# A change to a kernel

A Trainium2 kernel in Tile for eight cores. Each change is traced through the code before it is run; then its result is given, and at the end why.

## The inputs

From the reference program:

~~~python
kernel_name = 'mk_prb_d2_jaxref_r8_4bf721'
~~~

The reference program's inputs, by name, type and shape, before any split over the cores:

~~~text
L0_attn_x: bfloat16 [2, 1024, 512]
L0_attn_Wqkv: bfloat16 [512, 384]
L0_attn_bqkv: bfloat16 [384]
L0_attn_Wo: bfloat16 [128, 512]
L0_attn_bo: bfloat16 [512]
L0_ffn_W_res: bfloat16 [16, 512]
L0_ffn_W_pre: bfloat16 [4, 512]
L0_ffn_W_post: bfloat16 [4, 512]
L0_ffn_H_res_base: bfloat16 [4, 4]
L0_ffn_H_pre_base: bfloat16 [4]
L0_ffn_H_post_base: bfloat16 [4]
L0_ffn_gate: bfloat16 [1]
L0_ffn_W_branch: bfloat16 [128, 128]
L1_attn_Wq: bfloat16 [4096, 512]
L1_attn_Wk_down: bfloat16 [256, 512]
L1_attn_Wv_down: bfloat16 [256, 512]
L1_attn_Wk_up: bfloat16 [1024, 256]
L1_attn_Wv_up: bfloat16 [1024, 256]
L1_attn_Wo: bfloat16 [512, 4096]
L1_ffn_weight: bfloat16 [512, 512]
L1_ffn_lora_A: bfloat16 [8, 512, 16]
L1_ffn_lora_B: bfloat16 [8, 16, 512]
L1_ffn_gw1: bfloat16 [32, 512]
L1_ffn_gb1: bfloat16 [32]
L1_ffn_ln_gamma: bfloat16 [32]
L1_ffn_ln_beta: bfloat16 [32]
L1_ffn_gw2: bfloat16 [8, 32]
L1_ffn_gb2: bfloat16 [8]
~~~

## The kernel

This version passes the check below.

~~~python
import contextlib
import ml_dtypes
import numpy as np
import concourse.bass as bass
from concourse import mybir
AL = mybir.AluOpType
AF = mybir.ActivationFunctionType
X = mybir.AxisListType.X
F32 = mybir.dt.float32
F16 = mybir.dt.float16
BF = mybir.dt.bfloat16
G8 = [list(range(8))]
ALL = ("core_a", "core_b", "hbm")
OUT_GROUPS = [(0, (0, 1, 2, 3)), (0, (4, 5, 6, 7)), (1, (7, 6, 5, 4)), (1, (3, 2)), (1, (1, 0))]
def input_shard_spec():
    return {
        "L0_attn_x": (None, ALL, None),
        "L1_attn_Wq": (ALL, None),
        "L1_attn_Wk_up": (ALL, None),
        "L1_attn_Wv_up": (ALL, None),
        "L1_attn_Wo": (None, ALL),
    }
def kernel(tc, ins, outs):
    nc = tc.nc
    V, A, G, PE, SP = nc.vector, nc.scalar, nc.gpsimd, nc.tensor, nc.sync
    out = outs[0]
    pid = SP.partition_id()
    eye = np.eye(128, dtype=np.float32)
    c_eye = nc.inline_tensor(eye, name="c_eye")
    c_idh = nc.inline_tensor(eye.astype(np.float16), name="c_idh")
    c_idb = nc.inline_tensor(eye.astype(ml_dtypes.bfloat16), name="c_idb")
    mask = np.zeros((128, 1024), np.float32)
    mask[:, 896:] = np.triu(np.full((128, 128), -1e30, np.float32), 1)
    c_mask = nc.inline_tensor(mask.astype(ml_dtypes.bfloat16), name="c_mask")
    c_sel = nc.inline_tensor(np.repeat(np.eye(8, dtype=np.float32)[:, None, :], 128, axis=1), name="c_sel")
    with tc.tile_pool(name="w", bufs=1) as wp, tc.tile_pool(name="wk", bufs=2) as wk, \
            tc.tile_pool(name="ps", bufs=1, space=bass.MemoryType.PSUM) as ps:
        def psS(shape, dt, name):
            return ps.tile(shape, dt, name=name, tag="S", bufs=2)
        def psT(shape, dt, name):
            return ps.tile(shape, dt, name=name, tag="T", bufs=2)
        def psO(shape, dt, name):
            return ps.tile(shape, dt, name=name, tag="O", bufs=1)
        def psR(shape, dt, name):
            return ps.tile(shape, dt, name=name, tag="R", bufs=1)
        xt = wp.tile([128, 2, 512], BF, name="xt")
        idb = wp.tile([128, 128], BF, name="idb")
        idh = wp.tile([128, 128], F16, name="idh")
        w24 = wp.tile([24, 512], BF, name="w24")
        b24 = wp.tile([128, 24], BF, name="b24")
        SP.dma_start(out=xt[:, 0, :], in_=ins["L0_attn_x"][0, :, :])
        A.dma_start(out=idb[:], in_=c_idb[:, :])
        SP.dma_start(out=xt[:, 1, :], in_=ins["L0_attn_x"][1, :, :])
        A.dma_start(out=w24[0:16, :], in_=ins["L0_ffn_W_res"][:, :])
        A.preload_act_table_set("natural_log_exp_and_others")
        SP.dma_start(out=w24[16:20, :], in_=ins["L0_ffn_W_pre"][:, :])
        SP.dma_start(out=w24[20:24, :], in_=ins["L0_ffn_W_post"][:, :])
        SP.dma_start(out=b24[:, 0:16], in_=ins["L0_ffn_H_res_base"][:, :].flatten().partition_broadcast(128))
        SP.dma_start(out=b24[:, 16:20], in_=ins["L0_ffn_H_pre_base"][:].partition_broadcast(128))
        SP.dma_start(out=b24[:, 20:24], in_=ins["L0_ffn_H_post_base"][:].partition_broadcast(128))
        SP.dma_start(out=idh[:], in_=c_idh[:, :])
        wqkv = wp.tile([128, 4, 384], BF, name="wqkv")
        SP.dma_start(out=wqkv[:], in_=ins["L0_attn_Wqkv"][:, :].rearrange("(c p) n -> p c n", p=128))
        bqkv = wp.tile([128, 3], BF, name="bqkv")
        SP.dma_start(out=bqkv[:], in_=ins["L0_attn_bqkv"][:].rearrange("(t p) -> p t", p=128))
        gate = wp.tile([128, 1], BF, name="gate")
        SP.dma_start(out=gate[:], in_=ins["L0_ffn_gate"][:].partition_broadcast(128))
        wbr = wp.tile([128, 128], BF, name="wbr")
        SP.dma_start(out=wbr[:], in_=ins["L0_ffn_W_branch"][:, :])
        wo0 = wp.tile([128, 512], BF, name="wo0")
        SP.dma_start(out=wo0[:], in_=ins["L0_attn_Wo"][:, :])
        bo0 = wp.tile([1, 512], BF, name="bo0")
        SP.dma_start(out=bo0[:], in_=ins["L0_attn_bo"][:].unsqueeze(0))
        ident = wp.tile([128, 128], F32, name="ident")
        SP.dma_start(out=ident[:], in_=c_eye[:, :])
        nat = wp.tile([128, 16, 512], BF, name="nat", tag="big1")
        wqn, won, wfn, wkdn, wvdn = nat[:, 0:4, :], nat[:, 4:8, :], nat[:, 8:12, :], nat[:, 12:14, :], nat[:, 14:16, :]
        SP.dma_start(out=wqn, in_=ins["L1_attn_Wq"][:, :].rearrange("(h p) n -> p h n", p=128))
        SP.dma_start(out=wkdn, in_=ins["L1_attn_Wk_down"][:, :].rearrange("(h p) n -> p h n", p=128))
        SP.dma_start(out=wvdn, in_=ins["L1_attn_Wv_down"][:, :].rearrange("(h p) n -> p h n", p=128))
        wkun = wp.tile([128, 256], BF, name="wkun")
        SP.dma_start(out=wkun[:], in_=ins["L1_attn_Wk_up"][:, :])
        wvun = wp.tile([128, 256], BF, name="wvun")
        SP.dma_start(out=wvun[:], in_=ins["L1_attn_Wv_up"][:, :])
        SP.dma_start(out=won, in_=ins["L1_attn_Wo"][:, :].rearrange("(h p) n -> p h n", p=128))
        SP.dma_start(out=wfn, in_=ins["L1_ffn_weight"][:, :].rearrange("(h p) n -> p h n", p=128))
        loA = wp.tile([128, 4, 8, 16], BF, name="loA")
        for cb in range(4):
            SP.dma_start(out=loA[:, cb, :, :], in_=ins["L1_ffn_lora_A"][:, cb * 128:(cb + 1) * 128, :].rearrange("e p r -> p e r"))
        loB = wp.tile([128, 512], BF, name="loB")
        SP.dma_start(out=loB[:], in_=ins["L1_ffn_lora_B"][:, :, :].rearrange("e r o -> (e r) o"))
        gw1n = wp.tile([32, 512], BF, name="gw1n")
        SP.dma_start(out=gw1n[:], in_=ins["L1_ffn_gw1"][:, :])
        gw2n = wp.tile([8, 32], BF, name="gw2n")
        SP.dma_start(out=gw2n[:], in_=ins["L1_ffn_gw2"][:, :])
        gv = wp.tile([128, 3, 32], BF, name="gv")
        for k, nm in enumerate(("gb1", "ln_gamma", "ln_beta")):
            SP.dma_start(out=gv[:, k, :], in_=ins["L1_ffn_" + nm][:].partition_broadcast(128))
        gb2 = wp.tile([128, 8], BF, name="gb2")
        SP.dma_start(out=gb2[:], in_=ins["L1_ffn_gb2"][:].partition_broadcast(128))
        maskb = wp.tile([128, 1024], BF, name="maskb")
        SP.dma_start(out=maskb[:], in_=c_mask[:, :])
        sel = wp.tile([128, 8], F32, name="sel")
        SP.dma_start(out=sel[:], in_=c_sel[bass.ds(pid, 1), :, :].rearrange("o p e -> (o p) e"))
        mhalf = wp.tile([128, 4], F32, name="mhalf")
        G.memset(mhalf[:], -0.5)
        EPSR = 1.1920929e-07
        epst = wp.tile([128, 2], F32, name="epst")
        G.memset(epst[:, 0:1], EPSR * 1e-5)
        G.memset(epst[:, 1:2], 1e-5)
        mone = wp.tile([128, 1], F32, name="mone")
        G.memset(mone[:], -1.0)
        oneb = wp.tile([128, 128], BF, name="oneb")
        G.memset(oneb[:], 1.0)
        def rsqrt(dst, src, tmp, scale, eps):
            A.activation(out=tmp, in_=src, func=AF.Ln, scale=scale, bias=eps)
            return A.activation(out=dst, in_=tmp, func=AF.Exp, scale=-0.5)
        Rk = [wp.tile([128, 2, 4, 5], F32, name="Rk%d" % k) for k in range(2)]
        Uk = [wp.tile([128, 2, 4, 5], F32, name="Uk%d" % k) for k in range(2)]
        Sk = [wp.tile([128, 2, 4, 5], F32, name="Sk%d" % k) for k in range(2)]
        for k in range(2):
            G.memset(Rk[k][:], 0.0)
            G.memset(Uk[k][:], 0.0)
        w24T = wp.tile([128, 4, 24], BF, name="w24T")
        ptw = psT([128, 4, 24], BF, "ptw")
        for cb in range(4):
            PE.transpose(out=ptw[:, cb, :], in_=w24[:, cb * 128:(cb + 1) * 128], identity=idb[:24, :24])
        V.tensor_copy(out=w24T[:], in_=ptw[:])
        xbT = wp.tile([128, 4, 2, 128], BF, name="xbT")
        for b in range(2):
            pt = psS([128, 4, 128], BF, "pt")
            for cb in range(4):
                PE.transpose(out=pt[:, cb, :], in_=xt[:, b, cb * 128:(cb + 1) * 128], identity=idb[:])
            A.copy(out=xbT[:, :, b, :], in_=pt[:])
        lps = psR([128, 2, 24], F32, "lps")
        lw = psO([128, 24], F32, "lw")
        for cb in range(4):
            PE.matmul(lw[:], lhsT=oneb[:], rhs=w24T[:, cb, :], start=(cb == 0), stop=(cb == 3))
        w1s = wp.tile([128, 24], F32, name="w1s")
        A.copy(out=w1s[:], in_=lw[:])
        for b in range(2):
            for cb in range(4):
                PE.matmul(lps[:, b, :], lhsT=xbT[:, cb, b, :], rhs=w24T[:, cb, :], start=(cb == 0), stop=(cb == 3))
        st0 = wp.tile([128, 2, 6], F32, name="st0")
        mv0 = wp.tile([128, 2, 2], F32, name="mv0")
        for b in range(2):
            V.bn_stats(out=st0[:, b, :], in_=xt[:, b, :])
            V.bn_aggr(out=mv0[:, b, :], in_=st0[:, b, :])
        ve0 = wp.tile([128, 2, 2], F32, name="ve0")
        rq0 = wp.tile([128, 2, 2], F32, name="rq0")
        nm0 = wp.tile([128, 2], F32, name="nm0")
        V.tensor_scalar(out=nm0[:], in0=mv0[:, :, 0], scalar1=-1.0, scalar2=None, op0=AL.mult)
        rsqrt(rq0[:, 0, :], mv0[:, :, 1], ve0[:, 0, :], 1.0 + EPSR, epst[:, 0:1])
        lc = wp.tile([128, 2, 24], F32, name="lc")
        lg = wp.tile([128, 2, 24], F32, name="lg")
        for b in range(2):
            V.scalar_tensor_tensor(out=lc[:, b, :], in0=w1s[:], scalar=nm0[:, b:b + 1], in1=lps[:, b, :], op0=AL.mult, op1=AL.add)
        for b in range(2):
            V.scalar_tensor_tensor(out=lg[:, b, :], in0=lc[:, b, :], scalar=rq0[:, 0, b:b + 1], in1=b24[:], op0=AL.mult, op1=AL.add)
        rm = wp.tile([128, 2, 4], F32, name="rm")
        V.tensor_reduce(out=rm[:], in_=lg[:, :, 0:16].rearrange("p b (i j) -> p b i j", i=4), axis=X, op=AL.max)
        Zc = wp.tile([128, 2, 4, 4], F32, name="Zc")
        V.tensor_tensor(out=Zc[:], in0=lg[:, :, 0:16].rearrange("p b (i j) -> p b i j", i=4),
                        in1=rm[:].unsqueeze(3).to_broadcast([128, 2, 4, 4]), op=AL.subtract)
        cm = wp.tile([128, 2, 4], F32, name="cm")
        V.tensor_reduce(out=cm[:], in_=Zc[:].rearrange("p b i j -> p b j i"), axis=X, op=AL.max)
        Zd = wp.tile([128, 2, 4, 4], F32, name="Zd")
        V.tensor_tensor(out=Zd[:], in0=Zc[:], in1=cm[:].unsqueeze(2).to_broadcast([128, 2, 4, 4]), op=AL.subtract)
        Zr = [wp.tile([128, 2, 4, 4], F32, name="Zr%d" % k) for k in range(2)]
        V.tensor_scalar(out=Zr[0][:], in0=Zd[:], scalar1=-6.0, scalar2=None, op0=AL.max)
        ZT = Zr[0][:].rearrange("p b i j -> p b j i")
        V.tensor_tensor(out=Zd[:, :, :, 0:3], in0=Zr[0][:, :, :, 0:3], in1=Zr[0][:, :, :, 1:4], op=AL.subtract)
        V.tensor_tensor(out=Zr[1][:, :, :, 0:3], in0=ZT[:, :, :, 0:3], in1=ZT[:, :, :, 1:4], op=AL.subtract)
        A.activation(out=Uk[0][:, :, :, 0:4], in_=cm[:].unsqueeze(2).to_broadcast([128, 2, 4, 4]), func=AF.Exp, scale=10.0)
        A.activation(out=Rk[0][:, :, :, 4], in_=Zr[0][:, :, :, 3], func=AF.Exp, scale=10.0)
        A.activation(out=Rk[0][:, :, :, 1:4], in_=Zd[:, :, :, 0:3], func=AF.Exp, scale=10.0)
        A.activation(out=Rk[1][:, :, :, 4], in_=ZT[:, :, :, 3], func=AF.Exp, scale=10.0)
        sk_ready = A.activation(out=Rk[1][:, :, :, 1:4], in_=Zr[1][:, :, :, 0:3], func=AF.Exp, scale=10.0)
        KT = wp.tile([128, 2, 4, 4], F32, name="KT")
        A.activation(out=KT[:], in_=ZT, func=AF.Exp, scale=10.0)
        gsig = wp.tile([128, 1], F32, name="gsig")
        g1 = wp.tile([128, 1], F32, name="g1")
        Pk = wp.tile([128, 2, 4, 4], F32, name="Pk")
        Pg = wp.tile([128, 2, 4, 4], F32, name="Pg")
        Sk_last = [None]
        marks = {}
        pdr = wp.tile([128, 2, 512], BF, name="pdr", tag="sh4")
        G.memset(pdr[:], 0.0)
        def half(k):
            for b in range(2):
                V.tensor_tensor_scan(out=Sk[k][:, b, :, :].rearrange("p r m -> p (r m)"), data0=Rk[k][:, b, :, :].rearrange("p r m -> p (r m)"),
                                     data1=Uk[k][:, b, :, :].rearrange("p r m -> p (r m)"), initial=0.0, op0=AL.mult, op1=AL.add)
            for b in range(2):
                Sk_last[0] = V.reciprocal(out=Uk[1 - k][:, b, :, 0:4], in_=Sk[k][:, b, :, 4].unsqueeze(1).to_broadcast([128, 4, 4]))
        with tc.issue_after(sk_ready.ins):
            rsqrt(rq0[:, 1, :], mv0[:, :, 1], ve0[:, 1, :], 1.0, epst[:, 1:2])
        with tc.high_priority():
            for it in range(50):
                half(0)
                half(1)
                marks[it] = Sk_last[0].ins
                if it in (43, 47):
                    V.tensor_copy(out=pdr[:, it // 47, 0:1], in_=Uk[0][:, 0, 0, 0:1])
        xh = wp.tile([128, 2, 512], F16, name="xh")
        nmr0 = wp.tile([128, 2], F32, name="nmr0")
        G.tensor_tensor(out=nmr0[:], in0=nm0[:], in1=rq0[:, 1, :], op=AL.mult)
        xhT = wp.tile([128, 4, 2, 128], F16, name="xhT", tag="sh5")
        for b in range(2):
            with tc.issue_after(sk_ready.ins):
                A.activation(out=xh[:, b, :], in_=xt[:, b, :], func=AF.Identity, scale=rq0[:, 1, b:b + 1], bias=nmr0[:, b:b + 1])
            pt = psT([128, 4, 128], F16, "pt")
            for cb in range(4):
                PE.transpose(out=pt[:, cb, :], in_=xh[:, b, cb * 128:(cb + 1) * 128], identity=idh[:])
            A.copy(out=xhT[:, :, b, :], in_=pt[:])
        ge = wp.tile([128, 1], F32, name="ge")
        gneg = wp.tile([128, 1], F32, name="gneg")
        gab = wp.tile([128, 2], F32, name="gab")
        G.tensor_scalar(out=gab[:, 0:1], in0=gate[:], scalar1=0.0, scalar2=None, op0=AL.min)
        G.tensor_scalar(out=ge[:], in0=gate[:], scalar1=-1.0, scalar2=None, op0=AL.mult)
        G.tensor_scalar(out=gneg[:], in0=ge[:], scalar1=0.0, scalar2=None, op0=AL.min)
        G.tensor_tensor(out=gab[:, 1:2], in0=gab[:, 0:1], in1=gneg[:], op=AL.add)
        gex = wp.tile([128, 3], F32, name="gex")
        with tc.issue_after(sk_ready.ins):
            A.activation(out=gex[:, 0:2], in_=gab[:], func=AF.Exp)
            G.tensor_scalar(out=gex[:, 1:2], in0=gex[:, 1:2], scalar1=1.0, scalar2=None, op0=AL.add)
            A.activation(out=gex[:, 2:3], in_=gneg[:], func=AF.Exp)
            G.tensor_tensor(out=gex[:, 1:2], in0=gex[:, 1:2], in1=mone[:], op=AL.pow)
            G.tensor_tensor(out=gsig[:], in0=gex[:, 0:1], in1=gex[:, 1:2], op=AL.mult)
            G.tensor_tensor(out=g1[:], in0=gex[:, 2:3], in1=gex[:, 1:2], op=AL.mult)
            hl = lg[:, :, 16:24].rearrange("p b (k n) -> p b k n", k=2)
            hx = wp.tile([128, 2, 2], F32, name="hx")
            V.tensor_reduce(out=hx[:], in_=hl, axis=X, op=AL.max)
            hd = wp.tile([128, 2, 2, 4], F32, name="hd")
            G.tensor_tensor(out=hd[:], in0=hl, in1=hx[:].unsqueeze(3).to_broadcast([128, 2, 2, 4]), op=AL.subtract)
            he = wp.tile([128, 2, 2, 4], F32, name="he")
            A.activation(out=he[:], in_=hd[:], func=AF.Exp)
            hs = wp.tile([128, 2, 2, 2], F32, name="hs")
            G.tensor_tensor(out=hs[:], in0=he[:, :, :, 0:2], in1=he[:, :, :, 2:4], op=AL.add)
            G.tensor_tensor(out=hs[:, :, :, 0], in0=hs[:, :, :, 0], in1=hs[:, :, :, 1], op=AL.add)
            G.tensor_tensor(out=hs[:, :, :, 1], in0=hs[:, :, :, 0], in1=mone[:].unsqueeze(2).to_broadcast([128, 2, 2]), op=AL.pow)
            hp = wp.tile([128, 2, 2, 4], F32, name="hp")
            G.tensor_tensor(out=hp[:], in0=he[:], in1=hs[:, :, :, 1].unsqueeze(3).to_broadcast([128, 2, 2, 4]), op=AL.mult)
        bq = wp.tile([128, 3], F32, name="bq")
        G.tensor_copy(out=bq[:], in_=bqkv[:])
        kv = wp.tile([128, 2, 2, 128], F16, name="kv")
        q0 = wp.tile([128, 2, 128], F16, name="q0")
        for which, dst in ((0, q0[:]), (1, kv[:, 0, :, :])):
            pq = psT([128, 2, 128], F32, "pq")
            for cb in range(4):
                PE.matmul(pq[:], lhsT=wqkv[:, cb, which * 128:(which + 1) * 128], rhs=xhT[:, cb, :, :],
                          start=(cb == 0), stop=(cb == 3))
            A.activation(out=dst, in_=pq[:], func=AF.Identity, bias=bq[:, which:which + 1])
        for b in range(2):
            pq = psT([128, 128], F32, "pq")
            for cb in range(4):
                PE.matmul(pq[:], lhsT=xhT[:, cb, b, :], rhs=wqkv[:, cb, 256:384], start=(cb == 0), stop=(cb == 3))
            A.copy(out=kv[:, 1, b, :], in_=pq[:])
        kvg = wp.tile([128, 8, 2, 2, 128], F16, name="kvg", tag="big3")
        with tc.collective(replica_groups=G8, shared_outs=[kvg[:]], sems=1) as cx:
            inc = cx.remote_dma_broadcast_einops(kvg[:].rearrange("p r a b t -> p r (a b t)"),
                                                 kv[:].rearrange("p a b t -> p (a b t)"),
                                                 remote_sem=cx.sems[0], repeat="R p f -> S p R f")
            cx.wait_inc(cx.sems[0], inc, acquire=[kvg[:]])
        isq = float(1.0 / np.sqrt(128.0))
        x1p = [psR([128, 512], F32, "x1p0"), psO([128, 512], F32, "x1p1")]
        dgp = wp.tile([128, 2, 2, 4, 128], F16, name="dgp", tag="sh3")
        dgg = wp.tile([128, 128], F16, name="dgg")
        G.tensor_tensor(out=dgg[:], in0=idh[:], in1=g1[:].to_broadcast([128, 128]), op=AL.mult)
        for b in range(2):
            for k in range(2):
                G.tensor_tensor(out=dgp[:, b, k, :, :], in0=idh[:].unsqueeze(1).to_broadcast([128, 4, 128]),
                                in1=hp[:, b, k, :].unsqueeze(2).to_broadcast([128, 4, 128]), op=AL.mult)
        for b in range(2):
            PE.matmul(x1p[b][:], lhsT=idb[:], rhs=xt[:, b, :], start=True, stop=False)
            PE.matmul(x1p[b][:], lhsT=oneb[0:1, :], rhs=bo0[:], start=False, stop=False)
            PE.matmul(x1p[b][:], lhsT=dgg[:], rhs=xh[:, b, :], start=False, stop=False)
        for b in range(2):
            s0 = psS([128, 1024], F32, "S")
            for hh in range(2):
                PE.matmul(s0[:, hh * 512:(hh + 1) * 512], lhsT=q0[:, b, :], rhs=kvg[:, hh * 4:hh * 4 + 4, 0, b, :],
                          start=True, stop=True)
            nm = wk.tile([128, 1], F32, name="nm0")
            sb = wk.tile([128, 1024], BF, name="sb0", bufs=3, tag="sm")
            A.copy(out=sb[:], in_=s0[:])
            with tc.issue_after(marks[22 + 8 * b]):
                V.tensor_tensor(out=sb[:, 0:512], in0=sb[:, 0:512], in1=sb[:, 512:1024], op=AL.max)
                V.tensor_tensor(out=sb[:, 0:256], in0=sb[:, 0:256], in1=sb[:, 256:512], op=AL.max)
                V.tensor_tensor(out=sb[:, 0:128], in0=sb[:, 0:128], in1=sb[:, 128:256], op=AL.max)
                V.tensor_reduce(out=nm[:], in_=sb[:, 0:128], axis=X, op=AL.max, negate=True)
            nms = wk.tile([128, 1], F32, name="nms0")
            G.tensor_scalar(out=nms[:], in0=nm[:], scalar1=isq, scalar2=None, op0=AL.mult)
            p0 = wk.tile([128, 1024], F16, name="p0")
            l0 = wk.tile([128, 1], F32, name="l0")
            A.activation(out=p0[:], in_=s0[:], func=AF.Exp, scale=isq, bias=nms[:], accum_out=l0[:])
            li = wk.tile([128, 1], F32, name="li0")
            G.tensor_tensor(out=li[:], in0=l0[:], in1=mone[:], op=AL.pow)
            dg = wk.tile([128, 128], F16, name="dg0")
            G.tensor_tensor(out=dg[:], in0=idh[:], in1=li[:].to_broadcast([128, 128]), op=AL.mult)
            o0 = psS([128, 128], F32, "o0")
            for kt in range(8):
                if kt % 4 == 0:
                    pp = psT([128, 4, 128], F32, "pp")
                PE.matmul(pp[:, kt % 4, :], lhsT=p0[:, kt * 128:(kt + 1) * 128], rhs=dg[:], start=True, stop=True)
                if kt % 4 == 3:
                    ppT = wk.tile([128, 4, 128], F16, name="ppT")
                    A.copy(out=ppT[:], in_=pp[:])
                    for k2 in range(4):
                        kk = kt - 3 + k2
                        PE.matmul(o0[:], lhsT=kvg[:, kk, 1, b, :], rhs=ppT[:, k2, :], start=(kk == 0), stop=(kk == 7))
            oT = wk.tile([128, 128], F16, name="oT0")
            A.activation(out=oT[:], in_=o0[:], func=AF.Identity, bias=bq[:, 2:3])
            PE.matmul(x1p[b][:], lhsT=oT[:], rhs=wo0[:], start=False, stop=False)
            px = psT([128, 128], F32, "px")
            for n in range(4):
                PE.matmul(px[:], lhsT=xh[:, b, n * 128:(n + 1) * 128], rhs=dgp[:, b, 0, n, :], start=(n == 0), stop=(n == 3))
            xpT = wk.tile([128, 128], F16, name="xpT")
            A.copy(out=xpT[:], in_=px[:])
            py = psT([128, 128], F32, "px")
            PE.matmul(py[:], lhsT=xpT[:], rhs=wbr[:], start=True, stop=True)
            yb = wk.tile([128, 128], F16, name="yb")
            A.copy(out=yb[:], in_=py[:])
            for n in range(4):
                PE.matmul(x1p[b][:, n * 128:(n + 1) * 128], lhsT=dgp[:, b, 1, n, :], rhs=yb[:], start=False, stop=False)
        wqT = wp.tile([128, 4, 4, 128], BF, name="wqT")
        woT = wp.tile([128, 4, 512], BF, name="woT")
        wdT = wp.tile([128, 4, 8, 2, 32], BF, name="wdT")
        wkuT = wp.tile([128, 2, 128], BF, name="wkuT")
        wvuT = wp.tile([128, 2, 128], BF, name="wvuT")
        wfT = wp.tile([128, 4, 512], BF, name="wfT")
        gw1T = wp.tile([128, 4, 32], BF, name="gw1T")
        gw2T = wp.tile([32, 8], F32, name="gw2T")
        def tr4(name):
            return psT([128, 4, 128], BF, "ptw")
        for kv_, src in ((0, wkdn), (1, wvdn)):
            for r in range(2):
                p4 = tr4("d")
                for cb in range(4):
                    PE.transpose(out=p4[:, cb, :], in_=src[:, r, cb * 128:(cb + 1) * 128], identity=idb[:])
                A.copy(out=wdT[:, :, 4 * r:4 * r + 4, kv_, :], in_=p4[:].rearrange("p c (h l) -> p c h l", h=4))
        for h in range(4):
            p4 = tr4("q")
            for cb in range(4):
                PE.transpose(out=p4[:, cb, :], in_=wqn[:, h, cb * 128:(cb + 1) * 128], identity=idb[:])
            A.copy(out=wqT[:, :, h, :], in_=p4[:])
        p4 = tr4("u")
        for jj in range(2):
            PE.transpose(out=p4[:, jj, :], in_=wkun[:, jj * 128:(jj + 1) * 128], identity=idb[:])
            PE.transpose(out=p4[:, 2 + jj, :], in_=wvun[:, jj * 128:(jj + 1) * 128], identity=idb[:])
        A.copy(out=wkuT[:], in_=p4[:, 0:2, :])
        A.copy(out=wvuT[:], in_=p4[:, 2:4, :])
        for ob in range(4):
            p4 = tr4("f")
            for cb in range(4):
                PE.transpose(out=p4[:, cb, :], in_=wfn[:, ob, cb * 128:(cb + 1) * 128], identity=idb[:])
            A.copy(out=wfT[:, :, ob * 128:(ob + 1) * 128], in_=p4[:])
        for ob in range(4):
            p4 = tr4("o")
            for h in range(4):
                PE.transpose(out=p4[:, h, :], in_=won[:, ob, h * 128:(h + 1) * 128], identity=idb[:])
            A.copy(out=woT[:, :, ob * 128:(ob + 1) * 128], in_=p4[:])
        p4 = psT([128, 4, 32], BF, "ptw")
        for cb in range(4):
            PE.transpose(out=p4[:, cb, :], in_=gw1n[:, cb * 128:(cb + 1) * 128], identity=idb[:32, :32])
        A.copy(out=gw1T[:], in_=p4[:])
        p4 = psT([32, 8], BF, "ptw")
        PE.transpose(out=p4[:], in_=gw2n[:], identity=idb[:8, :8])
        A.copy(out=gw2T[:], in_=p4[:])
        for b in range(2):
            V.scalar_tensor_tensor(out=Pk[:, b, :, :], in0=KT[:, b, :, :], scalar=gsig[:], in1=Uk[1][:, b, :, 0:4], op0=AL.mult, op1=AL.mult)
        for b in range(2):
            V.tensor_tensor(out=Pg[:, b, :, :], in0=Pk[:, b, :, :], in1=Uk[0][:, b, 0, 0:4].unsqueeze(2).to_broadcast([128, 4, 4]), op=AL.mult)
        x1 = wp.tile([128, 2, 512], F32, name="x1", tag="sh2")
        dgr = wp.tile([128, 2, 4, 4, 128], F16, name="dgr", tag="big2")
        st = wp.tile([128, 2, 6], F32, name="ln1_st")
        mv = wp.tile([128, 2, 2], F32, name="ln1_mv")
        rs = wp.tile([128, 2], F32, name="ln1_rs")
        ve = wp.tile([128, 2], F32, name="ln1_ve")
        x16 = wp.tile([128, 2, 512], F16, name="x16")
        xn32 = wp.tile([128, 2, 512], F32, name="xn32", tag="sh0")
        xnT16 = [wp.tile([128, 4, 128], F16, name="xnT16%d" % b) for b in range(2)]
        xnT32 = wp.tile([128, 2, 2, 4, 128], F16, name="xnT32", tag="sh1")
        xg = [wp.tile([128, 8, 4, 128], F16, name="xg%d" % b) for b in range(2)]
        latS = [wp.tile([128, 16, 4, 8], F16, name="latS%d" % b) for b in range(2)]
        LT = [wp.tile([128, 128, 4, 8], F16, name="LT%d" % b, tag="big%d" % (3 + b)) for b in range(2)]
        cnt = wp.tile([128, 16], F32, name="cnt")
        cntg = wp.tile([128, 8, 16], F32, name="cntg")
        dgs = wp.tile([128, 2, 128], F16, name="dgs")
        QT = wp.tile([128, 4, 2, 1024], F16, name="QT", tag="big1")
        def project_q(b, hf, h):
            pq = psT([128, 512], F32, "pp")
            for cb in range(4):
                last = PE.matmul(pq[:], lhsT=wqT[:, cb, h, :], rhs=xg[b][:, hf * 4:hf * 4 + 4, cb, :], start=(cb == 0), stop=(cb == 3))
            A.activation(out=QT[:, h, b, hf * 512:(hf + 1) * 512], in_=pq[:], func=AF.Copy, scale=isq)
            return last
        kvt = {}
        def kv_tiles():
            KVt = wp.tile([128, 2, 2, 1024], F16, name="KVt", tag="big2")
            kvt["k"] = KVt[:, 0, :, :]
            kvt["v"] = KVt[:, 1, :, :].rearrange("p b (h d) -> p b h d", h=8)
        def project_k(b, hf):
            pk = psT([128, 512], F32, "pp")
            for jj in range(2):
                last = PE.matmul(pk[:], lhsT=wkuT[:, jj, :], rhs=LT[b][:, :, jj, hf * 4:hf * 4 + 4].rearrange("p a h -> p h a"),
                          start=(jj == 0), stop=(jj == 1))
            V.tensor_copy(out=kvt["k"][:, b, hf * 512:(hf + 1) * 512], in_=pk[:])
            return last
        def project_v(b, hf):
            pv = psT([128, 4, 128], F32, "pp")
            for h4 in range(4):
                for jj in range(2):
                    last = PE.matmul(pv[:, h4, :], lhsT=LT[b][:, :, 2 + jj, hf * 4 + h4], rhs=wvuT[:, jj, :], start=(jj == 0), stop=(jj == 1))
            V.tensor_copy(out=kvt["v"][:, b, hf * 4:hf * 4 + 4, :], in_=pv[:])
            return last
        pd = psS([128, 512], F32, "pd")
        for k in range(2):
            for _ in range((12, 8)[k]):
                PE.matmul(pd[:], lhsT=idb[:], rhs=pdr[:, k, :], start=True, stop=True)
        with tc.collective(replica_groups=G8, shared_outs=[xg[0][:], xg[1][:], LT[0][:], LT[1][:], cntg[:]], sems=5) as cx:
            def gather(k, dst, src, tile_):
                inc = cx.remote_dma_broadcast_einops(dst, src, remote_sem=cx.sems[k], repeat="R p f -> S p R f")
                cx.wait_inc(cx.sems[k], inc, acquire=[tile_])
            def normT(b):
                pt = psT([128, 4, 128], F32, "pt")
                for cb in range(4):
                    PE.matmul(pt[:, cb, :], lhsT=x16[:, b, cb * 128:(cb + 1) * 128], rhs=dgs[:, b, :], start=True, stop=True)
                evac = A.copy(out=xnT16[b][:], in_=pt[:])
                gather(b, xg[b][:].rearrange("p r c t -> p r (c t)"), xnT16[b][:].rearrange("p c t -> p (c t)"), xg[b][:])
                return evac
            for b in range(2):
                for i in range(4):
                    for j in range(4):
                        k = i * 4 + j
                        if k % 4 == 2 or k == (1, 15)[b]:
                            A.activation(out=dgr[:, b, i, j, :], in_=idh[:], func=AF.Copy, scale=Pg[:, b, j, i:i + 1])
                        elif k % 4 == 1 or (k % 4 == 3 and b == 1):
                            G.tensor_tensor(out=dgr[:, b, i, j, :], in0=idh[:], in1=Pg[:, b, j, i:i + 1].to_broadcast([128, 128]), op=AL.mult)
                        else:
                            V.tensor_scalar(out=dgr[:, b, i, j, :], in0=idh[:], scalar1=Pg[:, b, j, i:i + 1], scalar2=None, op0=AL.mult)
                for i in range(4):
                    for j in range(4):
                        PE.matmul(x1p[b][:, i * 128:(i + 1) * 128], lhsT=dgr[:, b, i, j, :], rhs=xh[:, b, j * 128:(j + 1) * 128],
                                  start=False, stop=(i == 3 and j == 3))
                with tc.high_priority():
                    V.bn_stats(out=st[:, b, :], in_=x1p[b][:])
                    V.bn_aggr(out=mv[:, b, :], in_=st[:, b, :])
                    x16_op = V.tensor_scalar(out=x16[:, b, :], in0=x1p[b][:], scalar1=mv[:, b, 0:1], scalar2=None, op0=AL.subtract)
                with tc.issue_after(evac0.ins) if b == 1 else contextlib.nullcontext():
                    rs_last = rsqrt(rs[:, b:b + 1], mv[:, b, 1:2], ve[:, b:b + 1], 1.0, epst[:, 1:2])
                    dgs_op = A.activation(out=dgs[:, b, :], in_=idh[:], func=AF.Copy, scale=rs[:, b:b + 1])
                with tc.high_priority():
                    V.tensor_scalar(out=xn32[:, b, :], in0=x1p[b][:], scalar1=mv[:, b, 0:1], scalar2=rs[:, b:b + 1],
                                    op0=AL.subtract, op1=AL.mult)
                if b == 0:
                    evac0 = normT(0)
            def latents(b):
                pl = psS([128, 8, 16, 4], F32, "pl")
                xv = xnT16[b][:].rearrange("p c (x jj jp) -> p c jp x jj", jj=4, jp=2)
                for hk in range(8):
                    for cb in range(4):
                        for jp in range(2):
                            PE.matmul(pl[64 * jp:64 * jp + 64, hk, :, :], lhsT=wdT[:, cb, hk, :, :].rearrange("p k l -> p (k l)"),
                                      rhs=xv[:, cb, jp, :, :], start=(cb == 0), stop=(cb == 3))
                A.copy(out=latS[b][:].rearrange("p x j h -> p h x j"), in_=pl[:])
                gather(2 + b, LT[b][:].rearrange("p (r x) j h -> p r (x j h)", r=8), latS[b][:].rearrange("p x j h -> p (x j h)"), LT[b][:])
            latents(0)
            normT(1)
            for b in range(2):
                pt = psT([128, 4, 128], F32, "pt")
                for cb in range(4):
                    PE.transpose(out=pt[:, cb, :], in_=xn32[:, b, cb * 128:(cb + 1) * 128], identity=ident[:])
                xt_last = A.copy(out=xnT32[:, b, 0, :, :], in_=pt[:])
                V.tensor_tensor(out=xnT32[:, b, 1, :, :], in0=pt[:], in1=xnT32[:, b, 0, :, :], op=AL.subtract)
            for b in range(2):
                with tc.issue_after(xt_last.ins):
                    A.copy(out=x1[:, b, :], in_=x1p[b][:])
            with tc.high_priority():
                oh = wp.tile([128, 2, 2, 8], F32, name="oh")
                tg = wp.tile([128, 2, 2], F32, name="tg")
                ph = psS([128, 2, 32], F32, "ph")
                for b in range(2):
                    for w in range(2):
                        for cb in range(4):
                            PE.matmul(ph[:, b, :], lhsT=xnT32[:, b, w, cb, :], rhs=gw1T[:, cb, :], start=(w == 0 and cb == 0), stop=(w == 1 and cb == 3))
                hh = wp.tile([128, 2, 32], F32, name="hh")
                V.tensor_tensor(out=hh[:], in0=ph[:], in1=gv[:, 0, :].unsqueeze(1).to_broadcast([128, 2, 32]), op=AL.add)
                hst = wp.tile([128, 2, 6], F32, name="hst")
                hmv = wp.tile([128, 2, 2], F32, name="hmv")
                hrs = wp.tile([128, 2], F32, name="hrs")
                for b in range(2):
                    V.bn_stats(out=hst[:, b, :], in_=hh[:, b, :])
                    V.bn_aggr(out=hmv[:, b, :], in_=hst[:, b, :])
                hve = wp.tile([128, 2], F32, name="hve")
                rsqrt(hrs[:], hmv[:, :, 1], hve[:], 1.0, epst[:, 1:2])
                for b in range(2):
                    V.tensor_scalar(out=hh[:, b, :], in0=hh[:, b, :], scalar1=hmv[:, b, 0:1], scalar2=hrs[:, b:b + 1], op0=AL.subtract, op1=AL.mult)
                V.tensor_tensor(out=hh[:], in0=hh[:], in1=gv[:, 1, :].unsqueeze(1).to_broadcast([128, 2, 32]), op=AL.mult)
                V.tensor_tensor(out=hh[:], in0=hh[:], in1=gv[:, 2, :].unsqueeze(1).to_broadcast([128, 2, 32]), op=AL.add)
                V.tensor_scalar(out=hh[:], in0=hh[:], scalar1=0.0, scalar2=None, op0=AL.max)
            for h in range(4):
                project_q(0, 0, h)
            latents(1)
            kv_tiles()
            k_last = project_k(0, 0)
            v_last = project_v(0, 0)
            with tc.high_priority():
                phT = psR([32, 2, 128], F32, "ph")
                for b in range(2):
                    with tc.issue_after(k_last.ins):
                        PE.transpose(out=phT[:, b, :], in_=hh[:, b, :], identity=ident[:])
                hT = wp.tile([32, 2, 128], F32, name="hT")
                V.tensor_copy(out=hT[:], in_=phT[:])
                pg = psR([128, 2, 8], F32, "ph")
                for b in range(2):
                    with tc.issue_after(v_last.ins):
                        PE.matmul(pg[:, b, :], lhsT=hT[:, b, :], rhs=gw2T[:], start=True, stop=True)
                gt = wp.tile([128, 2, 8], F32, name="gt")
                V.tensor_tensor(out=gt[:], in0=pg[:], in1=gb2[:].unsqueeze(1).to_broadcast([128, 2, 8]), op=AL.add)
                m8 = wp.tile([128, 2, 8], F32, name="m8")
                for b in range(2):
                    V.max(out=m8[:, b, :], in_=gt[:, b, :])
                for b in range(2):
                    V.tensor_tensor(out=oh[:, b, :, :], in0=gt[:, b, :].unsqueeze(1).to_broadcast([128, 2, 8]),
                                    in1=m8[:, b, 0:2].unsqueeze(2).to_broadcast([128, 2, 8]), op=AL.is_equal)
                dm = wp.tile([128, 2], F32, name="dm")
                V.tensor_tensor(out=dm[:], in0=m8[:, :, 1], in1=m8[:, :, 0], op=AL.subtract)
                ed = wp.tile([128, 2], F32, name="ed")
                A.activation(out=ed[:], in_=dm[:], func=AF.Exp)
                V.tensor_scalar(out=dm[:], in0=ed[:], scalar1=1.0, scalar2=None, op0=AL.add)
                V.reciprocal(out=tg[:, :, 0], in_=dm[:])
                V.tensor_tensor(out=tg[:, :, 1], in0=tg[:, :, 0], in1=ed[:], op=AL.mult)
                ones = wp.tile([128, 128], F32, name="ones")
                G.memset(ones[:], 1.0)
                pc = psR([128, 16], F32, "ph")
                for b in range(2):
                    PE.matmul(pc[:], lhsT=ones[:], rhs=oh[:, b, :, :].rearrange("p k e -> p (k e)"), start=(b == 0), stop=(b == 1))
                V.tensor_copy(out=cnt[:], in_=pc[:])
                gather(4, cntg[:], cnt[:], cntg[:])
        call = wp.tile([128, 16], F32, name="call")
        V.tensor_reduce(out=call[:], in_=cntg[:].rearrange("p r e -> p e r"), axis=X, op=AL.add)
        V.tensor_scalar(out=call[:], in0=call[:], scalar1=768.0, scalar2=0.0625, op0=AL.is_le, op1=AL.mult)
        resid = wp.tile([128, 2, 512], F32, name="resid")
        rd = wp.tile([128, 768], F16, name="rd", tag="sh5")
        resid16 = rd[:, 0:512]
        dsel = rd[:, 512:768].rearrange("p (k q) -> p k q", k=2)
        def ffn(b):
            wk0 = wk.tile([128, 2, 8], F32, name="wk0")
            for k in range(2):
                V.scalar_tensor_tensor(out=wk0[:, k, :], in0=oh[:, b, k, :], scalar=tg[:, b, k:k + 1],
                                       in1=call[:, k * 8:(k + 1) * 8], op0=AL.mult, op1=AL.mult)
            we = wk.tile([128, 8], F32, name="we")
            V.tensor_tensor(out=we[:], in0=wk0[:, 0, :], in1=wk0[:, 1, :], op=AL.add)
            pa = psR([128, 8, 16], F32, "pa")
            for cb in range(4):
                PE.matmul(pa[:], lhsT=xnT16[b][:, cb, :], rhs=loA[:, cb, :, :], start=(cb == 0), stop=(cb == 3))
            tm = wk.tile([128, 8, 16], F16, name="tm")
            V.tensor_tensor(out=tm[:], in0=pa[:], in1=we[:].unsqueeze(2).to_broadcast([128, 8, 16]), op=AL.mult)
            ptm = psR([128, 128], F16, "pa")
            PE.transpose(out=ptm[:], in_=tm[:].rearrange("p e r -> p (e r)"), identity=idh[:])
            tmT = wk.tile([128, 128], F16, name="tmT")
            A.copy(out=tmT[:], in_=ptm[:])
            pf = psR([128, 512], F32, "pa")
            for cb in range(4):
                PE.matmul(pf[:], lhsT=xnT16[b][:, cb, :], rhs=wfT[:, cb, :], start=(cb == 0), stop=False)
            PE.matmul(pf[:], lhsT=tmT[:], rhs=loB[:], start=False, stop=True)
            V.tensor_tensor(out=resid[:, b, :], in0=pf[:], in1=x1[:, b, :], op=AL.add)
            if b == 1:
                G.tensor_copy(out=resid16, in_=resid[:, 1, :])
                for k in (14, 15):
                    t = TILES[k][3]
                    G.tensor_tensor(out=dsel[:, k - 14, :], in0=idh[:], in1=sel[:, t:t + 1].to_broadcast([128, 128]), op=AL.mult)
        def units(b, hf):
            return [lambda h=h: project_q(b, hf, h) for h in range(4)] + [lambda: project_k(b, hf), lambda: project_v(b, hf)]
        TILES = [(g, gi, b, t) for g, (b, tiles) in enumerate(OUT_GROUPS) for gi, t in enumerate(tiles)]
        NT = len(TILES)
        state = {"ev": 0}
        parts = {}
        Ps, invs, invBs = {}, {}, {}
        def score_units(k):
            g, gi, b, t = TILES[k]
            n = (t + 1) * 128
            P = Ps[k] = wk.tile([128, 4, n], F16, name="P", **({"tag": "Pq%d" % k, "bufs": 1} if k in (13, 15) else {"tag": "P"}))
            nmx = wk.tile([128, 4], F32, name="nmx")
            ls = wk.tile([128, 4], F32, name="ls")
            inv = invs[k] = wk.tile([128, 4], F16, name="inv", bufs=4)
            hstep = 1 if n > 512 else 2
            def unit(h0):
                s = psS([128, 1024], F32, "S")
                for hx_ in range(hstep):
                    h = h0 + hx_
                    o = hx_ * 512
                    for c0 in range(0, n, 512):
                        c1 = min(n, c0 + 512)
                        PE.matmul(s[:, o + c0:o + c1], lhsT=QT[:, h, b, t * 128:(t + 1) * 128], rhs=kvt["k"][:, b, c0:c1], start=True, stop=True)
                for hx_ in range(hstep):
                    h = h0 + hx_
                    o = hx_ * 512
                    sm = wk.tile([128, 1024], F32, name="sm", bufs=3)
                    V.tensor_tensor_reduce(out=sm[:, 0:n], in0=s[:, o:o + n], in1=maskb[:, 1024 - n:1024], scale=-1.0, scalar=3.0e38,
                                           op0=AL.add, op1=AL.min, accum_out=nmx[:, h:h + 1])
                    A.activation(out=P[:, h, :], in_=sm[:, 0:n], func=AF.Exp, bias=nmx[:, h:h + 1], scale=-1.0, accum_out=ls[:, h:h + 1])
                if h0 + hstep == 4:
                    with nc.allow_low_precision("softmax weights"):
                        V.reciprocal(out=inv[:], in_=ls[:])
                    if 3 <= k < 12:
                        scr = tc.dram_tile([128, 4], F16, name="scr%d" % k)
                        SP.dma_start(out=scr, in_=inv[:])
                        invBs[k] = wk.tile([128, 128, 4], F16, name="invD")
                        SP.dma_start(out=invBs[k][:].rearrange("p q h -> p (q h)"), in_=scr.flatten().partition_broadcast(128))
            return [lambda h0=h0: unit(h0) for h0 in range(0, 4, hstep)]
        def value_units(k):
            g, gi, b, t = TILES[k]
            P, inv = Ps.pop(k), invs.pop(k)
            po = {}
            PTs = {}
            chunks = [list(range(c, min(c + 2, t + 1))) for c in range(0, t + 1, 2)]
            def trans(c):
                kts = chunks[c]
                pp = psT([128, 2, 512], F16, "pp")
                for j, kt in enumerate(kts):
                    for h in range(4):
                        PE.transpose(out=pp[:, j, h * 128:(h + 1) * 128], in_=P[:, h, kt * 128:(kt + 1) * 128], identity=idh[:])
                PT = PTs[c] = wk.tile([128, 2, 512], F16, name="PT", bufs=3)
                state["ev"] += 1
                m = len(kts)
                if state["ev"] % 2 == 0 and k < 15:
                    A.copy(out=PT[:, 0:m, :], in_=pp[:, 0:m, :])
                else:
                    V.tensor_copy(out=PT[:, 0:m, :], in_=pp[:, 0:m, :])
            def av(c):
                if c == 0:
                    po[0] = psS([128, 512], F32, "po") if k in (13, 15) else psO([128, 512], F32, "po")
                for j, kt in enumerate(chunks[c]):
                    PE.matmul(po[0][:], lhsT=kvt["v"][:, b, kt, :], rhs=PTs[c][:, j, :], start=(kt == 0), stop=(kt == t))
            invB = {}
            def inverse():
                if k in invBs:
                    invB[0] = invBs.pop(k)[:].rearrange("p q h -> p h q")
                    return
                pb = psT([128, 512], F32, "pp") if k < 4 else psS([128, 512], F32, "pb")
                for h in range(4):
                    PE.matmul(pb[:, h * 128:(h + 1) * 128], lhsT=inv[:, h:h + 1].to_broadcast([128, 128]), rhs=idh[:], start=True, stop=True)
                invB[0] = wk.tile([128, 4, 128], F16, name="invB")
                A.copy(out=invB[0][:], in_=pb[:].rearrange("p (h q) -> p h q", h=4))
                invB[0] = invB[0][:]
            OT = {}
            def norm():
                OT[0] = wk.tile([128, 4, 128], F16, name="OT", bufs=5)
                V.tensor_tensor(out=OT[0][:], in0=po[0][:].rearrange("p (h q) -> p h q", h=4), in1=invB[0], op=AL.mult)
            def oproj():
                if gi == 0:
                    parts[g] = wp.tile([128, len(OUT_GROUPS[g][1]), 512], BF, name="part%d" % g, tag=("sh0", "sh1", "sh2", "sh3", "part4")[g])
                pr = psT([128, 512], F32, "pp") if k == 15 else psR([128, 512], F32, "pa")
                if k >= 14:
                    PE.matmul(pr[:], lhsT=dsel[:, k - 14, :], rhs=resid16, start=True, stop=False)
                for h in range(4):
                    PE.matmul(pr[:], lhsT=OT[0][:, h, :], rhs=woT[:, h, :], start=(h == 0 and k < 14), stop=(h == 3))
                if k < 14:
                    V.scalar_tensor_tensor(out=parts[g][:, gi, :], in0=resid[:, b, :], scalar=sel[:, t:t + 1], in1=pr[:],
                                           op0=AL.mult, op1=AL.add)
                else:
                    A.copy(out=parts[g][:, gi, 0:320], in_=pr[:, 0:320])
                    V.tensor_copy(out=parts[g][:, gi, 320:512], in_=pr[:, 320:512])
                if gi == len(OUT_GROUPS[g][1]) - 1:
                    emit(g)
            nchunk = len(chunks)
            us = []
            for c in range(nchunk + 1):
                if c < nchunk:
                    us.append(lambda c=c: trans(c))
                if c == min(1, nchunk - 1):
                    us.append(inverse)
                if c >= 1:
                    us.append(lambda c=c: av(c - 1))
            us.append(norm)
            return us, oproj
        def exchange(cx, g, s0, s1, ro, fin):
            b, tiles = OUT_GROUPS[g]
            inc = cx.remote_dma_broadcast_einops(ro[:].rearrange("p g n -> p (g n)"), parts[g][:].rearrange("p g n -> p (g n)"), remote_sem=cx.sems[s0],
                                                 reduce="R (S h) n -> S h n", op=AL.add)
            cx.wait_inc(cx.sems[s0], inc, acquire=[ro[:]])
            inc = cx.remote_dma_broadcast_einops(fin[:].rearrange("p g n -> p (g n)"), ro[:].rearrange("p g n -> p (g n)"), remote_sem=cx.sems[s1],
                                                 repeat="R h n -> S (R h) n")
            cx.wait_inc(cx.sems[s1], inc, acquire=[fin[:]])
            for gi, t in enumerate(tiles):
                (G if g < 3 else SP if gi % 2 == 0 else A).dma_start(out=out[b, t * 128:(t + 1) * 128, :], in_=fin[:, gi, :])
        def emit(g):
            ng = len(OUT_GROUPS[g][1])
            if g < 3:
                ro = wk.tile([16, ng, 512], BF, name="ro", bufs=1)
                fin = wk.tile([128, ng, 512], BF, name="fin", tag="fin", bufs=1)
            else:
                ro = wk.tile([16, ng, 512], BF, name="ro%d" % g, bufs=1)
                fin = wk.tile([128, ng, 512], BF, name="fin%d" % g, bufs=1)
            with tc.collective(replica_groups=G8, shared_ins=[parts[g][:]], shared_outs=[ro[:], fin[:]], sems=2) as cx:
                exchange(cx, g, 0, 1, ro, fin)
        def merge(a, b):
            res = []
            na, nb = len(a), len(b)
            j = 0
            for i, u in enumerate(a):
                res.append(u)
                while j < nb and 3 * (j + 1) * na <= 4 * (i + 1) * nb:
                    res.append(b[j])
                    j += 1
            return res + b[j:]
        fill = units(0, 1) + units(1, 1) + units(1, 0)
        for u in score_units(0):
            u()
        late = []
        ahead = {k: [k + 1] for k in range(11)}
        ahead[11], ahead[12] = [12, 13], [14, 15]
        for k in range(13):
            us, oproj = value_units(k)
            nl = 0 if k < 4 else min(len(late), 2)
            seq = us[:2] + [late.pop(0) for _ in range(nl)] + us[2:]
            su = [u for k2 in ahead.get(k, ()) for u in score_units(k2)]
            fl = [fill.pop(0) for _ in range((2, 2, 2, 3, 3, 3, 3)[k] if k < 7 else 0)]
            seq = merge(seq, su)
            for q, u in enumerate(fl):
                seq.insert(min(3 * q, len(seq)), u)
            for u in seq:
                u()
            if k == 2:
                ffn(0)
                ffn(1)
            late.append(oproj)
        (ua, oa), (ub, ob_), (uc, oc) = (value_units(k) for k in (13, 14, 15))
        ta0, ta1, ia, va0, va1, na = ua
        tb, ib, vb, nb_ = ub
        tc_, ic, vc, nc_ = uc
        for u in [ta0, ia, ta1, va0, va1, late[0], tb, ib, na, tc_, ic, vb, oa, nb_, vc, nc_, ob_, oc]:
            u()
~~~

## The check

Each version is built for the chip and then run in the instruction-level simulator with its race detector on. The run must end, and the outputs must be finite and agree with the reference within bounds. A version can fail by a data race, a semaphore race, a deadlock, NaN or inf, wrong values, a read of memory that it has not written, or a refusal by the build. The simulator fills memory that was never written with NaN and refuses most reads of bytes that still belong to an earlier tile. Tile gives a tile its slot at its first write; tiles of one tag take their slots in the order in which the code first writes them, while other ready work may be reordered; a deadlock over slots is found when the kernel is built.

## Change 1, to the kernel above

~~~diff
--- before.py
+++ after.py
@@ -11,7 +11,7 @@
 BF = mybir.dt.bfloat16
 G8 = [list(range(8))]
 ALL = ("core_a", "core_b", "hbm")
-OUT_GROUPS = [(0, (0, 1, 2, 3)), (0, (4, 5, 6, 7)), (1, (7, 6, 5, 4)), (1, (3, 2)), (1, (1, 0))]
+OUT_GROUPS = [(0, (0, 1, 2, 3)), (0, (4, 5, 6, 7)), (1, (7, 6, 5)), (1, (4, 3)), (1, (2, 1, 0))]
 def input_shard_spec():
     return {
         "L0_attn_x": (None, ALL, None),
@@ -648,18 +648,26 @@
                 V.tensor_tensor(out=OT[0][:], in0=po[0][:].rearrange("p (h q) -> p h q", h=4), in1=invB[0], op=AL.mult)
             def oproj():
                 if gi == 0:
-                    parts[g] = wp.tile([128, len(OUT_GROUPS[g][1]), 512], BF, name="part%d" % g, tag=("sh0", "sh1", "sh2", "sh3", "part4")[g])
-                pr = psT([128, 512], F32, "pp") if k == 15 else psR([128, 512], F32, "pa")
+                    parts[g] = wp.tile([128, len(OUT_GROUPS[g][1]), 512], BF, name="part%d" % g, tag=("sh0", "sh1", "sh2", "sh3", "sh0")[g])
+                if k == 15:
+                    for q in range(2):
+                        ph_ = psT([128, 256], F32, "pp")
+                        PE.matmul(ph_[:], lhsT=dsel[:, k - 14, :], rhs=resid16[:, q * 256:(q + 1) * 256], start=True, stop=False)
+                        for h in range(4):
+                            PE.matmul(ph_[:], lhsT=OT[0][:, h, :], rhs=woT[:, h, q * 256:(q + 1) * 256], start=False, stop=(h == 3))
+                        (A.copy if q == 0 else V.tensor_copy)(out=parts[g][:, gi, q * 256:(q + 1) * 256], in_=ph_[:])
+                    emit(g)
+                    return
+                pr = psR([128, 512], F32, "pa")
                 if k >= 14:
                     PE.matmul(pr[:], lhsT=dsel[:, k - 14, :], rhs=resid16, start=True, stop=False)
                 for h in range(4):
                     PE.matmul(pr[:], lhsT=OT[0][:, h, :], rhs=woT[:, h, :], start=(h == 0 and k < 14), stop=(h == 3))
-                if k < 14:
+                if k == 14:
+                    A.copy(out=parts[g][:, gi, :], in_=pr[:])
+                else:
                     V.scalar_tensor_tensor(out=parts[g][:, gi, :], in0=resid[:, b, :], scalar=sel[:, t:t + 1], in1=pr[:],
                                            op0=AL.mult, op1=AL.add)
-                else:
-                    A.copy(out=parts[g][:, gi, 0:320], in_=pr[:, 0:320])
-                    V.tensor_copy(out=parts[g][:, gi, 320:512], in_=pr[:, 320:512])
                 if gi == len(OUT_GROUPS[g][1]) - 1:
                     emit(g)
             nchunk = len(chunks)
@@ -682,10 +690,10 @@
                                                  repeat="R h n -> S (R h) n")
             cx.wait_inc(cx.sems[s1], inc, acquire=[fin[:]])
             for gi, t in enumerate(tiles):
-                (G if g < 3 else SP if gi % 2 == 0 else A).dma_start(out=out[b, t * 128:(t + 1) * 128, :], in_=fin[:, gi, :])
+                (G if g < 2 else SP if gi % 2 == 0 or g == 2 else A).dma_start(out=out[b, t * 128:(t + 1) * 128, :], in_=fin[:, gi, :])
         def emit(g):
             ng = len(OUT_GROUPS[g][1])
-            if g < 3:
+            if g != 3:
                 ro = wk.tile([16, ng, 512], BF, name="ro", bufs=1)
                 fin = wk.tile([128, ng, 512], BF, name="fin", tag="fin", bufs=1)
             else:
~~~

### Trace

1. The diff, hunk by hunk.
 - `OUT_GROUPS`: g2 becomes (7,6,5), g3 (4,3), g4 (2,1,0). This alters `TILES`, `gi`, the shapes of `parts[g]`, `ro` and `fin`, and the moments of `emit`.
 - `oproj`, allocation: `parts[4]` moves from its own tag `part4` to `sh0` (pool `wp`, bufs=1).
 - `oproj`, k == 15: one `psT([128,512])` becomes two `psT([128,256])`, each with five matmuls, evacuated by A for q=0 and V for q=1, then `emit(g)` and return.
 - `oproj`, other k: `pr` is always `psR`. k == 14 is evacuated by A alone over 512 columns; the rest keeps `V.scalar_tensor_tensor`.
 - `exchange`: output DMAs of g2 go from G to SP.
 - `emit`: the condition `g != 3` puts g4 on tags `ro` and `fin` (bufs=1); g3 keeps its own.

2. Tile numbering. New `TILES`: k=0..3 is g0, 4..7 is g1, k=8,9,10 is g2 with t=7,6,5, k=11,12 is g3 with t=4,3, k=13,14,15 is g4 with t=2,1,0. The old list gave k=8..15 the same t=7..0. So b and t per k are unchanged; only g and gi move. `ffn` reads `TILES[k][3]` for 14 and 15, still t=1 and t=0. `Ps` tags, `invBs` and `ahead` depend on k and t only, so they are unchanged. Every output row is still written once.

3. Is every `emit` reached, and after its group's last part? The `late` list: after k=0..3 it holds 4; k=4 pops 2 and appends, 3; k=5 leaves 2; k=6 leaves 1; then each k pops one and appends one. After k=12 it is [oproj12].
 - oproj10 (gi=2 of 3) runs within k=11 and emits g2.
 - oproj11 (gi=0) runs within k=12 and allocates `parts[3]`. `late[0]` is oproj12 (gi=1 of 2) and emits g3.
 - `oa` is k=13, gi=0, which allocates `parts[4]`. `ob_` is k=14, gi=1. `oc` is k=15, gi=2, which emits g4.
 In the closing list `oa` precedes `ob_` and `oc`, so the name `parts[4]` exists before use. No emit is skipped or doubled: the k=15 branch returns before the general test.

4. Is each of the three planes of `parts[4]` fully written before the exchange reads it? Plane 0: k=13 satisfies neither `k == 14` nor `k == 15`, so `V.scalar_tensor_tensor(out=parts[g][:, gi, :]` writes 512 columns. Plane 1: `A.copy(out=parts[g][:, gi, :], in_=pr[:])` writes 512. Plane 2: q=0 writes 0:256 and q=1 writes 256:512. All 1536 columns are covered, and the reads are of tracked tiles.

5. Values at k=15. For q=0 the group is dsel×`resid16[:, 0:256]` with start=True, then h=0..3 with start=False and stop at h=3; q=1 takes columns 256:512 of both operands. Residual and output projection are each added once. `dsel[:, 1, :]` carries `sel[:, 0]`, right for t=0. The dtypes per matmul are those of the former k=15 lines, and 256 fp32 columns are 1 KiB, within a bank.
 For k=14: `pr` starts with dsel×resid16 (start=True), and the h matmuls have `start=(h == 0 and k < 14)` = False. For k=13: start at h=0, no dsel, residual added by V. All three sums are complete.

6. Can the two halves disturb each other's accumulation or collide in a bank? Tag "T" has bufs=2, and PSUM tiles are padded to one bank: S takes 2×4 KiB = 4 banks, T 2, O 1, R 1, total 8 as before. q=0 and q=1 are successive tiles of the tag, here in different banks. The Trainium skill's PSUM page says `first_mm` clears bits only in the bank holding the output, so q=1's start leaves q=0's bits alone. A reads one bank and V the other, while PE writing q=1 is not in the bank A reads. No collision.
 Do T slots free up? Earlier T tiles (`pp` of k=14, 15) are evacuated into `PT` by units already listed before `oc`; none is needed after. No cycle. That k=15 copies go to SBUF halves of `parts[4]`, which do not overlap, closes the write side too.

7. Slot `sh0`. Its users in order: `xn32` [128,2,512] F32 = 4096 B, `part0` [128,4,512] BF = 4096 B, now `part4` [128,3,512] BF = 3072 B. It fits. Does `part4` overwrite `part0` while exchange 0 still reads it? The first write of `part4` is V at `oa`; `part0` is read by `remote_dma_broadcast_einops(fin..., parts[g]...)` in collective 0, declared `shared_ins=[parts[g][:]]`. A Tile release depends on all accessors, so V's write waits for that reader.
 Could a peer still be reading this core's `part0`? The second phase sends `ro`, the result of the first, so a peer's contribution to `fin` follows its finished reduction. `wait_inc(cx.sems[s1], inc, acquire=[fin[:]])` with the full count therefore implies every peer is done. Whether the slot's release hangs on that wait or on the local read is inside the builder and not printed; if peers are pushed to rather than pulled from, the local read suffices. This is the one place where the printed lines do not close everything, though declaring `shared_ins` gives the collective the access to hold.

8. Could waiting for `part0` deadlock? Exchange 0 depends on k=0..3 parts of every core, all issued well before `oa`. Nothing in exchange 0 waits for k=13 work. No cycle.

9. Tags `ro` and `fin`: order of users is g0, g1, g2, g4, all bufs=1. Largest `fin` is [128,4,512] BF, 4096 B; g4 needs 3072. `fin` of g4 waits until g2's three SP DMAs have read theirs, and those need only exchange 2. Reuse of these shared outputs between collectives already occurs for g0→g1→g2 under the same declarations, and g4 declares `shared_outs=[ro[:], fin[:]]` likewise; the order holds by the tile release and the collective's ready signals. Exchange 2 does not wait on g4, so no circle on any core.

10. SP as issuer for g2. The condition parses as `G if g < 2 else (SP if gi % 2 == 0 or g == 2 else A)`: g2 all SP; g3 SP, A; g4 SP, A, SP. SP's `scr` traffic is for 3 <= k < 12; `score_units(11)` runs in k=10, before oproj10 emits in k=11. So even if g2's DMAs block SP, no printed softmax traffic queues behind them in code order. A's g3 DMA may delay later A copies, but exchange 3 does not depend on those. Plain same-dtype BF copies are legal on SP and A.

11. Exchange shapes: g2 and g4 now have n = 3×512 = 1536. `"R (S h) n -> S h n"` splits 128 partitions into 8×16, independent of n; the Trainium skill's DMA page puts the CCE maximum at 2048 elements, and 1536 is below it.

12. Space: removed are `part4` (2048 B) and the separate `ro4` and `fin4` (2048 B each per partition); `ro3` and `fin3` keep [.,2,512]. `sh2` and `sh3` hold 3072 and 2048 B in 4096 B slots. The total falls.

13. Weighing. Numbering, coverage, accumulation flags, banks, tags and queue order close on the printed lines. The riskiest new access is V's first write of `part4` into the slot of `part0`, ordered by the `shared_ins` declaration and the tile's release after exchange 0. What remains is a data or semaphore race there if the builder frees a shared input early. The forecast is a pass.

Verdict before the run: it passes the check (chance of passing: 80 in 100).

### Result

The version failed with a data race.

~~~text
concourse.bass_interp.WorkerRaceCondition: Worker process crashed during simulation: 2 (exit code 1)
Worker 2 raised bass_rust.RaceCondition: Multi-core race on part4_2721: prior op issued by core 1, current op issued by core 1 (detected on core 1)
WRITE(part4_2721) without proper synchronization with prior op READ(part0_1785) that updates collective_6_88 to 8, but this WRITE only waited on collective_6_88 >= 0.
Prior Instruction I-1912 :  PL RemoteDMABroadcastHostgenTriggerAnt wait:S[monotonic_255]>=R[Pool_monotonic_255_cnt] out=[dt.bfloat16@ro_1908_set:[[2048, 16], [1, 2048]]] in=[dt.bfloat16@part0_1785_set:[[2048, 128], [1, 2048]]] contiguous_bytes=4096 remote_sem=107 remote_sem_name=collective_6_88 local_sem_update=SyncUpdate(sync_type='semaphore', id=122, ant_name='DMAHOSTGEN1_88', update_mode='sem-add-imm', update_value=16, update_reg=None) src_stride_d=4194304 src_stride_i=262144 src_stride_j=0 dst_stride_s=0 dst_stride_i=262144 dst_stride_j=0 dim_i=16 dim_j=1 dst_shared=False cce=1 cce_dtype=6 [cut]
Current Instruction I-2727 : DVE TensorScalarPtr wait:S[PE_88]>=1064 out=[dt.bfloat16@part4_2721_set:[[1536, 128], [1, 512]]] in=[dt.float32@resid_1404_set+512:[[1024, 128], [1, 512]], dt.float32@sel_164_set+2:[[8, 128], [1, 1]], dt.float32@pa_2722_set:[[512, 128], [1, 512]]] op0=AluOpType.mult reverse0=False op1=AluOpType.add reverse1=False apply_transpose=False is_tensor_scalar_addr=False is_scalar_tensor_tensor=True is_tensor_tensor_scan=False negate_second_output=False  update:S[DVE_88]++1 layer=timed_kernel
Prior Instruction Traceback:
File "kernel.py", line 730, in kernel
u()
File "kernel.py", line 672, in oproj
emit(g)
File "kernel.py", line 703, in emit
exchange(cx, g, 0, 1, ro, fin)
File "kernel.py", line 686, in exchange
inc = cx.remote_dma_broadcast_einops(ro[:].rearrange("p g n -> p (g n)"), parts[g][:].rearrange(
~~~

## Trying a fix

Step 7 leaves open the slot that fails, and forecasts the wrong side. The change moves `part4` from tag `part4` to `sh0`, the slot of `part0`. The prior READ of `part0_1785` is exchange 0's `reduce=` broadcast, I-1912. That form is a pull: all eight cores read `part0`, and `collective_6_88` reaches 64 when they are done. The current I-2727 is the `V.scalar_tensor_tensor` of k=13, which writes `part4` after waiting on that semaphore only for 0; the 8 belongs to the reported read. `wait_inc` on `cx.sems[s0]` acquires only `ro`, so the slot's release knows nothing of peers' reads. The repair must tie later writes of `parts[g]` to this count. Doing so in `exchange` covers every group and keeps the shared slot, which a private tag would give up. `ro` is pushed, so local completion guards it.

~~~diff
--- before.py
+++ after.py
@@ -686,5 +686,5 @@
             inc = cx.remote_dma_broadcast_einops(ro[:].rearrange("p g n -> p (g n)"), parts[g][:].rearrange("p g n -> p (g n)"), remote_sem=cx.sems[s0],
                                                  reduce="R (S h) n -> S h n", op=AL.add)
-            cx.wait_inc(cx.sems[s0], inc, acquire=[ro[:]])
+            cx.wait_inc(cx.sems[s0], inc, acquire=[ro[:]], acquire_for_writing=[parts[g][:]])
             inc = cx.remote_dma_broadcast_einops(fin[:].rearrange("p g n -> p (g n)"), ro[:].rearrange("p g n -> p (g n)"), remote_sem=cx.sems[s1],
                                                  repeat="R h n -> S (R h) n")
~~~

The release of `part0` now includes the count of 64, so the first write of `part4` follows every peer's read. Exchange 0 needs only k=0..3 parts, so no circle arises, and no space is added. The remaining risks are that the tile's release may not carry the declared wait to the next tenant of `sh0`, and that `ro` and `fin`, now reused by g4, may hide a second fault. Both look small. Chance of passing: 82 in 100.

The patched version passed the check.

The run confirms that the added `acquire_for_writing=[parts[g][:]]` satisfies the race detector, and shows no second fault in `ro` or `fin`; the patched version was not run on a chip. The patch cures the fault: V's first write into the reused slot now waits for the peers' reads. It gives up only that overlap and no part of the change. Among the `parts`, just `part0`'s slot is written again after its exchange.

## Why change 1 failed

The rule that decides, from the settled tool facts: `wait_inc`, as called here, executes nothing, and its count does not by itself hold this core's later writes to a buffer that it does not name, or to that buffer's slot. In the passing kernel the same line was safe because `part4` had its own slot, and no `parts` slot was written again after its exchange.

On a chip no harm is shown by the message, but nothing in the code orders V's write after the peers' reads, so a late peer could read `part4`'s data in place of `part0`'s.

The trace in hindsight. Step 7 reached the right pair of tiles but closed it wrongly: "A Tile release depends on all accessors, so V's write waits for that reader." That reader is a pull, whose reads of this core's `part0` are counted on `collective_6_88`: the message names core 1's own, which brings it to 8, and all eight cores make 64. V's write carried no wait for any of that count. The same step quotes the wrong call: the broadcast into `fin` reads `ro`, while `parts[g]` is the source of the one into `ro`.

Its chain through `fin` proves at most that the peers are finished once that count is in. Later accesses to `fin` wait for it, but V's write does not touch `fin`. Step 7 left push or pull open, though `reduce=` settles it, and step 13 turned that into "if the builder frees a shared input early", with a pass. Both steps also took `shared_ins=[parts[g][:]]` for the order; `part0` was declared there, and the run still found its reads unordered with the write.

The reuse of `ro` and `fin` that step 9 defends remains in the patched version, which passed; both stood in `acquire=` from the start, as `parts[g]` did not.

To carry over. When the source of a `reduce=` broadcast is rewritten, or its slot goes to any later tile, check that the new write is ordered after the full count on that broadcast's semaphore. A `wait_inc` that names the source in `acquire=` or `acquire_for_writing=` does this; one that names only the destination does not by itself order the write, unless the write depends on a later access to that destination.
